# A change to a kernel

A Trainium2 kernel in Tile. Each change is traced through the code before it is run; then its result is given, and at the end why.

## The reference

~~~python
import numpy as np
import jax
import jax.numpy as jnp
def _softmax(x, axis=-1):
    return jax.nn.softmax(x, axis=axis)
def _gelu(x):
    return jax.nn.gelu(x, approximate=True)
def _silu(x):
    return jax.nn.silu(x)
def _sigmoid(x):
    return jax.nn.sigmoid(x)
def _layernorm(x, axis=-1, eps=1e-05):
    m = jnp.mean(x, axis=axis, keepdims=True)
    v = jnp.var(x, axis=axis, keepdims=True)
    return (x - m) / jnp.sqrt(v + eps)
def _scatter_add(tgt, idx, src, axis=0):
    return tgt.at[idx].add(src)
def _segment_sum(src, seg, n):
    return jax.ops.segment_sum(src, seg, n)
kernel_name = 'mk_gnn_ffn_d1_gnn_r8_190ec1'
def setup_inputs(seed: int=0):
    np.random.seed(seed)
    _w = jnp.asarray
    def _rec_inputs():
        import jax
        import jax.numpy as jnp
        _gk = jax.random.key(seed)
        x = -0.0002117 + 1 * jax.random.normal(jax.random.fold_in(_gk, 1), (12500, 256), jnp.float32)
        _s = jax.random.randint(jax.random.fold_in(_gk, 2), (100000,), 0, 12500, jnp.int32)
        _d = jax.random.randint(jax.random.fold_in(_gk, 3), (100000,), 0, 12500, jnp.int32)
        _loop = jnp.arange(12500, dtype=jnp.int32)
        src = jnp.concatenate([_s, _d, _loop])
        dst = jnp.concatenate([_d, _s, _loop])
        _o = jnp.argsort(dst, stable=True)
        src = src[_o]
        dst = dst[_o]
        edge_weight = jax.random.uniform(jax.random.fold_in(_gk, 12), (212500,), jnp.float32, 0.0, 1)
        return (x, src, dst, edge_weight)
    x, src, dst, edge_weight = _rec_inputs()
    def _L0_gnn_setup():
        import jax, jax.numpy as jnp
        import numpy as np
        N = 12500
        E = 400000
        F = 256
        EPS = 1e-05
        def _spmm_plus_eye(rows, cols, vals, X):
            msgs = vals[:, None] * X[cols]
            agg = jax.ops.segment_sum(msgs, rows, num_segments=N)
            return agg + X
        def _batchnorm_relu(x, gamma, beta):
            mean = jnp.mean(x, axis=0)
            var = jnp.mean(jnp.square(x - mean), axis=0)
            xn = (x - mean) * jax.lax.rsqrt(var + EPS)
            return jax.nn.relu(xn * gamma + beta)
        key = jax.random.key(seed)
        k1, k2, k3, k4, k5, k6 = jax.random.split(key, 6)
        stdv = 1.0 / np.sqrt(F)
        return {'feature': jax.random.normal(k1, (N, F), dtype=jnp.float32), 'rows': jax.random.randint(k2, (E,), 0, N, dtype=jnp.int32), 'cols': jax.random.randint(k3, (E,), 0, N, dtype=jnp.int32), 'vals': jax.random.uniform(k4, (E,), dtype=jnp.float32), 'W1': jax.random.uniform(k5, (F, F), jnp.float32, -stdv, stdv), 'W2': jax.random.uniform(k6, (F, F), jnp.float32, -stdv, stdv), 'gamma': jnp.ones((F,), jnp.float32), 'beta': jnp.zeros((F,), jnp.float32)}
    _L0_gnn_all = _L0_gnn_setup()
    _L0_gnn_in = {k: v for k, v in _L0_gnn_all.items() if k in ('W1', 'W2', 'gamma', 'beta')}
    del _L0_gnn_all
    def _L0_ffn_setup():
        import jax, jax.numpy as jnp
        import numpy as np
        NUM_EXPERTS = 8
        TOP_K = 2
        B, S, D = (8, 1024, 256)
        def _moe(tokens, router_w, w1, b1, w2, b2):
            N = tokens.shape[0]
            E = router_w.shape[0]
            logits = tokens.astype(jnp.float32) @ router_w.astype(jnp.float32).T
            probs = jax.nn.softmax(logits, axis=-1)
            rw, re = jax.lax.top_k(probs, TOP_K)
            if TOP_K > 1:
                rw = rw / jnp.maximum(rw.sum(-1, keepdims=True), 1e-12)
            rw = rw.astype(tokens.dtype)
            combine = jnp.zeros((N, E), tokens.dtype).at[jnp.arange(N)[:, None], re].set(rw)
            out = tokens
            for e in range(E):
                h = jax.nn.gelu(tokens @ w1[e] + b1[e], approximate=False)
                y = h @ w2[e] + b2[e]
                out = out + combine[:, e:e + 1] * y
            return out
        key = jax.random.key(seed)
        ks = jax.random.split(key, 4)
        scale = 1.0 / np.sqrt(D).astype(np.float32)
        return {'input_embeddings': jax.random.normal(ks[0], (B, S, D), jnp.float32), 'router_w': jax.random.normal(ks[1], (NUM_EXPERTS, D), jnp.float32) * scale, 'w1': jax.random.normal(ks[2], (NUM_EXPERTS, D, D), jnp.float32) * scale, 'b1': jnp.zeros((NUM_EXPERTS, D), jnp.float32), 'w2': jax.random.normal(ks[3], (NUM_EXPERTS, D, D), jnp.float32) * scale, 'b2': jnp.zeros((NUM_EXPERTS, D), jnp.float32)}
    _L0_ffn_all = _L0_ffn_setup()
    _L0_ffn_in = {k: v for k, v in _L0_ffn_all.items() if k in ('router_w', 'w1', 'b1', 'w2', 'b2')}
    del _L0_ffn_all
    return {'x': x, 'src': src, 'dst': dst, 'edge_weight': edge_weight, 'L0_gnn_W1': _L0_gnn_in['W1'], 'L0_gnn_W2': _L0_gnn_in['W2'], 'L0_gnn_gamma': _L0_gnn_in['gamma'], 'L0_gnn_beta': _L0_gnn_in['beta'], 'L0_ffn_router_w': _L0_ffn_in['router_w'], 'L0_ffn_w1': _L0_ffn_in['w1'], 'L0_ffn_b1': _L0_ffn_in['b1'], 'L0_ffn_w2': _L0_ffn_in['w2'], 'L0_ffn_b2': _L0_ffn_in['b2']}
def reference(x, src, dst, edge_weight, L0_gnn_W1, L0_gnn_W2, L0_gnn_gamma, L0_gnn_beta, L0_ffn_router_w, L0_ffn_w1, L0_ffn_b1, L0_ffn_w2, L0_ffn_b2):
    import jax
    import jax.numpy as jnp
    def _L0_gnn_ref(feature, rows, cols, vals, W1, W2, gamma, beta):
        import jax, jax.numpy as jnp
        import numpy as np
        N = 12500
        E = 400000
        F = 256
        EPS = 1e-05
        def _spmm_plus_eye(rows, cols, vals, X):
            msgs = vals[:, None] * X[cols]
            agg = jax.ops.segment_sum(msgs, rows, num_segments=N)
            return agg + X
        def _batchnorm_relu(x, gamma, beta):
            mean = jnp.mean(x, axis=0)
            var = jnp.mean(jnp.square(x - mean), axis=0)
            xn = (x - mean) * jax.lax.rsqrt(var + EPS)
            return jax.nn.relu(xn * gamma + beta)
        support = feature @ W1
        out = _spmm_plus_eye(rows, cols, vals, support)
        out = _batchnorm_relu(out, gamma, beta)
        out = _spmm_plus_eye(rows, cols, vals, out @ W2)
        return out
    def _L0_ffn_ref(input_embeddings, router_w, w1, b1, w2, b2):
        import jax, jax.numpy as jnp
        import numpy as np
        NUM_EXPERTS = 8
        TOP_K = 2
        B, S, D = (8, 1024, 256)
        def _moe(tokens, router_w, w1, b1, w2, b2):
            N = tokens.shape[0]
            E = router_w.shape[0]
            logits = tokens.astype(jnp.float32) @ router_w.astype(jnp.float32).T
            probs = jax.nn.softmax(logits, axis=-1)
            rw, re = jax.lax.top_k(probs, TOP_K)
            if TOP_K > 1:
                rw = rw / jnp.maximum(rw.sum(-1, keepdims=True), 1e-12)
            rw = rw.astype(tokens.dtype)
            combine = jnp.zeros((N, E), tokens.dtype).at[jnp.arange(N)[:, None], re].set(rw)
            out = tokens
            for e in range(E):
                h = jax.nn.gelu(tokens @ w1[e] + b1[e], approximate=False)
                y = h @ w2[e] + b2[e]
                out = out + combine[:, e:e + 1] * y
            return out
        b, s, d = input_embeddings.shape
        tokens = input_embeddings.reshape(b * s, d)
        return _moe(tokens, router_w, w1, b1, w2, b2).reshape(b, s, d)
    x = x + _L0_gnn_ref(_layernorm(x, axis=-1), src, dst, edge_weight, L0_gnn_W1, L0_gnn_W2, L0_gnn_gamma, L0_gnn_beta)
    x = x + _L0_ffn_ref(_layernorm(x, axis=-1)[None], L0_ffn_router_w, L0_ffn_w1, L0_ffn_b1, L0_ffn_w2, L0_ffn_b2)[0]
    return x
_drawn_inputs = setup_inputs
def setup_inputs(seed=0):
    import zlib
    import numpy as np
    out = dict(_drawn_inputs(seed))
    spreads = {'L0_gnn_gamma': (1.0, 0.2),
     'L0_gnn_beta': (0.0, 0.1),
     'L0_ffn_b1': (0.0, 0.675),
     'L0_ffn_b2': (0.0, 0.457)}
    factors = {}
    for name, (base, spread) in spreads.items():
        noise = np.random.default_rng([zlib.crc32(name.encode()), seed]).standard_normal(out[name].shape)
        drawn = base * np.exp(spread * noise) if base else spread * noise
        out[name] = jnp.asarray(drawn.astype(out[name].dtype))
    for name, factor in factors.items():
        out[name] = (out[name] * factor).astype(out[name].dtype)
    return out
~~~

## The kernel

This version passes the check below. Parts that the changes do not touch are left out, as marked.

~~~python
from contextlib import ExitStack
import concourse.bass as bass
import concourse.tile as tile
from concourse import mybir
from concourse.bass import ds
from concourse.masks import make_identity
from concourse._compat import with_exitstack
F32 = mybir.dt.float32
BF16 = mybir.dt.bfloat16
I32 = mybir.dt.int32
U16 = mybir.dt.uint16
AF = mybir.ActivationFunctionType
ALU = mybir.AluOpType
AX = mybir.AxisListType
PSUM = bass.MemoryType.PSUM
DRAM = bass.MemoryType.DRAM
P = 128
# ... lines 18 to 36 left out
):
    nc = tc.nc
    N, F = x.shape
    E = src.shape[0]
    NX = router_w.shape[0]
    KF = F // P
    NT = (N + P - 1) // P
    LAST = N - (NT - 1) * P
    G = 4
    groups = [(g, min(G, NT - g)) for g in range(0, NT, G)]
    EC = E // P
# ... lines 48 to 56 stand in the diff
    def rows(t):
        return LAST if t == NT - 1 else P
    cpool = ctx.enter_context(tc.tile_pool(name="const", bufs=1))
    accp = ctx.enter_context(tc.tile_pool(name="accp", bufs=1))
    dpool = ctx.enter_context(tc.tile_pool(name="dram", bufs=1, space=DRAM))
    class List:
        def __init__(self, name, slots, edges, down=False, joint=False):
            self.name, self.size, self.down, self.joint = name, slots * P * P, down, joint
            share = edges / E
            self.mean = (E - N) * share / N
            if joint:
                self.quads = [self.quad(g0, n) for g0, n in groups]
                self.WB = max(q[3] for q in self.quads)
            else:
                self.WB = self.blocks(0)
            self.NSB = int(N * share + 3 * (N * share) ** 0.5) // P + 2
            self.NEXT = NT * (1 + joint)
            self.NOV = self.size // P + self.NEXT
            self.OC = (self.NOV + P - 1) // P
            self.FRONT = P * joint
            self.PAD = (max(self.WB, self.NSB) + 1) * P
            self.edges = dpool.tile([self.FRONT + self.size + self.PAD, 3], I32, name=f"list{name}")
            self.ovrow = dpool.tile([P * self.OC, 2], I32, name=f"ovrow{name}")
            self.ovrel = dpool.tile([P * self.OC, 1], F32, name=f"ovrel{name}")
            self.NS = len(groups) if joint else NT
            self.starts = cpool.tile([1, self.NS + 1], I32, name=f"starts{name}")
            self.selfs = cpool.tile([1, 2], I32, name=f"selfs{name}")
            self.nover = cpool.tile([1, 1], I32, name=f"nover{name}")
        def blocks(self, t):
            mean = self.mean * rows(t)
            return int((mean + 2.5 * mean ** 0.5 + P - 1) // P)
        def quad(self, g0, n):
            tiles = list(range(g0, g0 + n))
            if self.down:
                tiles.reverse()
            lo, hi, a = [], [], 0.0
            for t in tiles:
                b = a + self.mean * rows(t)
                lo.append(max(0, int((a - 3.2 * a ** 0.5) // P)))
                hi.append(int((b + 3.2 * b ** 0.5 + P - 1) // P))
# ... lines 97 to 104 stand in the diff
    iota_all = cpool.tile([P, G * P], F32, name="iota_all")
    nc.gpsimd.iota(iota_all, pattern=[[1, G * P]], base=0, channel_multiplier=0,
                   allow_small_or_imprecise_dtypes=True)
    iota_row = iota_all[:, :P]
# ... lines 109 to 119 left out
    wg2 = cpool.tile([P, KF, F], F32, name="wg2")
    gam = cpool.tile([P, KF], F32, name="gam")
    bet = cpool.tile([P, KF], F32, name="bet")
    acc = accp.tile([P, NT, F], F32, name="acc")
    acc_flat = acc.rearrange("p t f -> p (t f)")
    accT = acc.rearrange("p t (k c) -> p k t c", k=KF)
    tab1 = dpool.tile([N, F], F32, name="tab1")
# ... lines 127 to 141 left out
    def layernorm(pool, z, y, n):
        mv = pool.tile([P, G, 2], F32, name="mv")
        for c in range(n):
            st = pool.tile([P, nc.vector.BN_STATS_DIM], F32, name="bnst")
            nc.vector.bn_stats(st, y[:, c, :])
            nc.vector.bn_aggr(mv[:, c, :], st)
        rstd = pool.tile([P, G], F32, name="rstd")
# ... lines 149 to 162 left out
    def beyond(lst, table):
        with tc.tile_pool(name="ovp", bufs=1) as op, \
                tc.tile_pool(name="ps_v", bufs=1, space=PSUM) as pso:
# ... lines 166 to 194 left out
        at = pool.tile([P, 2, n], I32, name=f"sat{n}")
# ... lines 196 to 201 left out
    def self_beyond(lst):
        with tc.tile_pool(name="slp", bufs=1) as op, \
                tc.tile_pool(name="ps_v", bufs=1, space=PSUM) as pso:
            n = nc.values_load(lst.selfs[0:1, 0:1], min_val=0, max_val=E // P + 1)
            with tc.For_i(0, n, 1):
                at = nc.values_load(lst.selfs[0:1, 1:2], engines=(mybir.EngineType.SP,), min_val=0,
                                    max_val=lst.FRONT + lst.size)
                win = op.tile([P, 1, 3], I32, name="win")
                nc.sync.dma_start(win[:, 0, :], lst.edges[ds(at, P), :])
                rt = self_rows(op, win, 1)
                ps = pso.tile([P, NT], F32, name="ps")
                self_block(op, rt[:, 0, :], rt[:, 1, :], win[:, 0, 2:3].bitcast(F32), ps, True, True)
                nc.vector.tensor_tensor(selfw, selfw, ps, op=ALU.add)
                nc.vector.tensor_single_scalar(lst.selfs[:, 1:2], lst.selfs[:, 1:2], P, op=ALU.add)
    def window(pool, lst, t):
        nb = lst.blocks(t)
        if t % 14 == 0:
            m = min(14, NT - t)
            _, at = nc.values_load_multi_w_load_instructions(
# ... lines 221 to 227 left out
    WB = LM.WB
    def spmm(pools, lst, table, turn, beside=None):
        wp, gp, slp, psg = pools
# ... lines 231 to 237 left out
        def prepare(k):
# ... lines 239 to 241 left out
            if j == 0:
                ready(t)
                rel = wp.tile([P, WB], F32, name="rel")
                nb = lst.blocks(t)
# ... lines 246 to 265 left out
        at = 0
# ... lines 267 to 280 left out
    def spmm4(pools, lst, table, turn, beside=None):
        rp, wp, gp, slp, psg, ring = pools
# ... lines 283 to 285 left out
        def load(q):
            if q >= len(groups) or q in raws:
                return
            nb = lst.quads[q][3]
            if q % 14 == 0:
                m = min(14, len(groups) - q)
                _, lst.at = nc.values_load_multi_w_load_instructions(
                    lst.starts[0:1, q:q + m], engines=(mybir.EngineType.SP,), min_val=0,
                    max_val=lst.FRONT + lst.size)
            raw = rp.tile([WQ, P, 3], I32, name="raw")
            nc.sync.dma_start(raw[:nb], lst.edges[ds(lst.at[q % 14], nb * P), :]
                              .rearrange("(b p) r -> b p r", p=P))
            raws[q] = raw
        def turned(q):
            if q >= len(groups) or q in wins:
                return
            nb = lst.quads[q][3]
# ... lines 303 to 313 left out
        def prepare(k):
# ... lines 315 to 317 left out
            tiles, lo, hi, nb = lst.quads[q]
# ... lines 319 to 327 left out
        def step(k):
            q, b = todo[k]
            tiles, lo, hi, nb = lst.quads[q]
# ... lines 331 to 344 left out
            for t, l, h in zip(tiles, lo, hi):
# ... lines 346 to 360 left out
                if b == h - 1:
                    if not left:
                        m = min(2, g0 + len(tiles) - pair)
                        pend.append((k + LAG, lambda v=(pair, ps, m): turn.done(*v)))
        at = 0
        for q, (g0, n) in enumerate(groups):
            between = turn(g0)
            m = lst.quads[q][3]
            done = 0
            for i in range(m):
                while pend and pend[0][0] <= at:
                    pend.pop(0)[1]()
                step(at)
                at += 1
                while done * m < len(between) * (i + 1):
                    between[done]()
                    done += 1
                if beside:
# ... lines 379 to 387 stand in the diff
                stack.enter_context(tc.tile_pool(name="gat", bufs=12)),
                stack.enter_context(tc.tile_pool(name="sel", bufs=11)),
                stack.enter_context(tc.tile_pool(name="ps_g", bufs=2, space=PSUM)), ring)
    def pools_of(stack):
        return (stack.enter_context(tc.tile_pool(name="win", bufs=6)),
                stack.enter_context(tc.tile_pool(name="gat", bufs=12)),
                stack.enter_context(tc.tile_pool(name="sel", bufs=12)),
                stack.enter_context(tc.tile_pool(name="ps_g", bufs=2, space=PSUM)))
    first_product = ctx.enter_context(ExitStack())
    ep = first_product.enter_context(tc.tile_pool(name="edges", bufs=1))
    wg1 = ep.tile([P, KF, F], F32, name="wg1")
    recp = first_product.enter_context(tc.tile_pool(name="rec", bufs=2))
    SMAX = 4 * P
    smask = ep.tile([P, SMAX], U16, name="smask")
    sheld = ep.tile([P, SMAX], F32, name="sheld")
# ... lines 403 to 409 stand in the diff
        return 0.1 + 0.00104 * n
    def size(ap):
        n = 1
        for d in ap.shape[1:]:
            n *= d
        return n
    def shaped(t, at, ap):
# ... lines 417 to 420 left out
        return t.rearrange(f"p ({' '.join(names)}) -> p {' '.join(names)}",
                           **dict(zip(names, ap.shape[1:])))
    class Part:
        def __init__(self, name, slots, c0, sign):
            self.name, self.n, self.c0, self.sign = name, slots, c0, sign
            self.keys = [ep.tile([P, P, slots], F32, name=f"key{name}{i}") for i in range(2)]
            self.wts = ep.tile([P, P, slots], F32, name=f"wts{name}")
            self.row = ep.tile([P, slots * P], I32, name=f"row{name}")
            self.mask = ep.tile([P, slots * P // 2], U16, name=f"mask{name}")
            self.held = ep.tile([P, slots * P // 2], F32, name=f"held{name}")
# ... lines 431 to 436 stand in the diff
            flat = "p c s -> p (c s)"
            to_w = self.wts.rearrange(flat)
            to_d = self.keys[1].rearrange(flat).bitcast(I32)
            n = min(EC - self.c0, self.n * P)
            if n < self.n * P:
                nc.vector.memset(self.row[:, n:], NT * P)
                nc.vector.memset(to_d[:, n:], 0)
                nc.vector.memset(to_w[:, n:], 0.0)
            for q, to, of in zip(queues, (self.row, to_d, to_w), (src, dst, edge_weight)):
                q.dma_start(to[:, :n],
                            of[:EC * P].rearrange("(p c) -> p c", p=P)[:, self.c0:self.c0 + n])
                if n < self.n * P and REST:
                    q.dma_start(to[:REST, n:n + 1], of[EC * P:E].rearrange("(p c) -> p c", c=1))
        def make_keys(self):
            flat = "p c s -> p (c s)"
            n = self.n * P
            k0, k1 = (k.rearrange(flat) for k in self.keys)
            t, d = k0.bitcast(I32), k1.bitcast(I32)
            nc.vector.tensor_tensor(t, self.row, d, op=ALU.is_equal)
            yield cost(n)
            nc.vector.tensor_single_scalar(t, t, 14, op=ALU.logical_shift_left)
            yield cost(n)
            nc.vector.tensor_tensor(self.row, self.row, t, op=ALU.bitwise_or)
            yield cost(n)
            nc.vector.tensor_scalar(t, self.row, 14, KEY, op0=ALU.logical_shift_left,
                                    op1=ALU.bitwise_or)
            yield cost(n)
            nc.vector.tensor_tensor(d, d, t, op=ALU.bitwise_or)
            yield cost(n)
# ... lines 466 to 471 stand in the diff
                                 bias=thr[:, t:t + 1], accum_out=less[:, t:t + 1])
        def counted(self, ring):
            nc.vector.memset(less[:, 0:1], float(self.n * P))
            pc = ring.tile([P, 4, P], F32, name="pt")[:, 0, :NT + 2]
            nc.tensor.matmul(pc, ones, less, start=True, stop=True)
            yield 1.0
            nc.vector.tensor_scalar(self.lt, pc, -0.5, 0.5 * self.n * P * P, op0=ALU.mult,
                                    op1=ALU.add)
            yield 0.3
    def exchange(p, views):
        at, todo = 0, []
        for (ka, kb), (oa, ob), (wa, wb) in zip(views(p.keys[p.cur]), views(p.keys[1 - p.cur]),
                                                views(p.wts)):
            todo.append((ka, kb, oa, ob, wa, wb, shaped(p.mask, at, ka), shaped(p.held, at, ka)))
            at += size(ka)
# ... lines 487 to 493 stand in the diff
                nc.scalar.copy(k2, kb)
                moved.append((ka, k2, oa, ob, wa, wb, m, h, w2))
                at += size(ka)
# ... lines 497 to 502 left out
        for ka, kb, oa, ob, wa, wb, m, h, w2 in todo:
            c = cost(size(ka))
            if not p.beside:
# ... lines 506 to 528 left out
    def runs(items, most=4):
        out = []
        for it in items:
            if out and out[-1][2] < most:
                first, step, m = out[-1]
# ... lines 534 to 543 left out
    def exchange_slots(prs):
        for pa, pb in sorted({(a[0].name, b[0].name) for a, b in prs}):
            mine = [(a, b) for a, b in prs if (a[0].name, b[0].name) == (pa, pb)]
            qa, qb = mine[0][0][0], mine[0][1][0]
            for f, d, m in runs([(a[1], b[1]) for a, b in mine]):
                ka, kb = every(qa.keys[qa.cur], f[0], d[0], m), every(qb.keys[qb.cur], f[1], d[1], m)
                wa, wb = every(qa.wts, f[0], d[0], m), every(qb.wts, f[1], d[1], m)
                mk, h, kh = shaped(smask, 0, ka), shaped(sheld, 0, ka), shaped(skhel, 0, ka)
                c = cost(size(ka))
                nc.scalar.copy(h, wa)
                nc.vector.tensor_copy(kh, ka)
                yield c
                nc.vector.tensor_tensor(mk, ka, kb, op=ALU.is_gt)
                yield c
                nc.vector.tensor_tensor(ka, ka, kb, op=ALU.min)
                yield c
                nc.vector.tensor_tensor(kb, kh, kb, op=ALU.max)
                yield c
                nc.vector.copy_predicated(wa, mk, wb)
                yield 2 * c
                nc.vector.copy_predicated(wb, mk, h)
                yield 2 * c
    def slot_step(where, j, low):
        prs = []
        for i in range(len(where)):
            if i >> j & 1:
                continue
            a, b = where[i], where[i + (1 << j)]
            if a is not None and b is not None:
                prs.append((a, b))
            elif (a is None) != (b is None):
                one = a if b is None else b
                where[i], where[i + (1 << j)] = (None, one) if low(i) else (one, None)
        return prs
    def swap(p, ring, negate=None):
        for word, t in ((0, p.keys[p.cur]), (1, p.wts)):
            for b in range(0, p.n, 4):
                n = min(4, p.n - b)
                pt = ring.tile([P, 4, P], F32, name="pt")
                for s in range(n):
                    nc.tensor.transpose(pt[:, s, :], t[:, :, b + s], ident)
                pt, to = pt[:, :n, :].rearrange("p s c -> p c s"), t[:, :, b:b + n]
                if negate is None or word:
                    nc.scalar.copy(to, pt)
                else:
                    for view, scale in negate(b, n):
                        nc.scalar.activation(view(to), view(pt), AF.Copy, scale=scale)
# ... lines 591 to 607 left out
    def row_to_slot(b, n):
        parts = []
# ... lines 610 to 614 left out
    def slot_signs(flip):
        def parts(b, n):
# ... lines 617 to 623 left out
    SWAP = 5.0
    def network(p, ring):
# ... lines 626 to 632 left out
        where, top = p.where, (p.n - 1).bit_length()
        for k in range(LG + 1, 2 * LG + top + 1):
            r = k - 2 * LG
            if r < 0:
                swap(p, ring, row_bits(k - LG - 1))
            elif r == 0:
                swap(p, ring, row_to_slot)
            else:
                swap(p, ring, slot_signs({where[i] for i in range(1 << top) if where[i] is not None
                                          and ((i >> (r - 1)) ^ (i >> r if r < top else 0)) & 1}))
            yield SWAP
            for j in reversed(range(r)):
                prs = slot_step(where, j, lambda i: r < top and i >> r & 1)
                yield from exchange_slots([((p, a), (p, b)) for a, b in prs])
                yield "step"
            for j in reversed(range(min(LG, k - LG))):
                yield from exchange(p, bit(j))
                yield "step"
            swap(p, ring)
            yield SWAP
# ... lines 653 to 677 stand in the diff
            t = p.keys[1 - p.cur].bitcast(I32)[:, :, s]
            rec = recp.tile([P, P, 3], I32, name="rec")
            nc.scalar.copy(rec[:, :, 2].bitcast(F32), p.wts[:, :, s])
            nc.vector.tensor_scalar(t, k, 14, 2 * SELF - 1, op0=ALU.logical_shift_right,
                                    op1=ALU.bitwise_and)
            yield cost(P)
            if lst.joint:
                nc.vector.tensor_scalar(rec[:, :, 0], k, SELF - 1, KEY, op0=ALU.bitwise_and,
                                        op1=ALU.bitwise_or)
            else:
                nc.vector.tensor_single_scalar(rec[:, :, 0], k, SELF - 1, op=ALU.bitwise_and)
            yield cost(P)
            nc.vector.tensor_copy(rec[:, :, 1].bitcast(F32), t)
            a = lst.FRONT + i * P * P
            nc.scalar.dma_start(lst.edges[a:a + P * P, :]
                                .rearrange("(p c) r -> p c r", p=P), rec)
            yield cost(P)
    begin = ep.tile([P, NT], F32, name="begin")
    total = ep.tile([P, NT], F32, name="total")
    sb = ep.tile([1, 2], F32, name="sb")
    exi = ep.tile([P, 2 * NT], I32, name="exi")
# ... lines 699 to 705 stand in the diff
    def begins(lst, lt):
        if lst.down:
            nc.vector.tensor_scalar(begin, lt[:, 1:NT + 1], -1.0, float(lst.FRONT + lst.size),
                                    op0=ALU.mult, op1=ALU.add)
            nc.vector.memset(sb[:, 1:2], float(lst.FRONT))
        else:
            nc.vector.tensor_single_scalar(begin, lt[:, :NT], float(lst.FRONT), op=ALU.add)
            nc.vector.tensor_single_scalar(sb[:, 1:2], lt[0:1, NT + 1:], float(lst.FRONT),
                                           op=ALU.add)
        yield 0.4
        if lst.joint:
            first = [q[0][0] for q in lst.quads]
            nc.vector.tensor_copy(lst.starts[:, :WHOLE], begin[0:1, first[0]:WHOLE * G:G])
            if WHOLE < len(groups):
                nc.vector.tensor_copy(lst.starts[:, WHOLE:WHOLE + 1], begin[0:1, first[-1]:first[-1] + 1])
# ... lines 721 to 724 left out
        nc.vector.tensor_scalar(sb[:, 0:1], lt[0:1, NT + 1:], -1.0,
# ... lines 726 to 746 left out
    def beyond_quads(lst):
        lo, hi = cap[:, :NT], cap[:, NT:]
        ends = ojunk[:, :NT]
        yield 0.1
        for t0, t1, step, q in [(c, WHOLE * G, G, 0) for c in range(G)] + \
                [(t, t + 1, 1, len(groups) - 1) for t in range(WHOLE * G, NT)]:
            tiles, l, h, _ = lst.quads[q]
# ... lines 754 to 762 left out
        nc.vector.tensor_tensor(lo, lo, ends, op=ALU.min)
        nc.vector.tensor_tensor(hi, hi, begin, op=ALU.max)
# ... lines 765 to 773 left out
    def offsets(lst):
# ... lines 775 to 789 left out
        OC = lst.OC
# ... lines 791 to 814 left out
    def self_weights(lst, pool, pairs, psl):
        at = nc.values_load(lst.starts[0:1, lst.NS:], engines=(mybir.EngineType.SP,), min_val=0,
                            max_val=lst.FRONT + lst.size)
        win = pool.tile([P, lst.NSB, 3], I32, name=f"swin{lst.name}")
        nc.sync.dma_start(win, lst.edges[ds(at, lst.NSB * P), :].rearrange("(p b) r -> p b r", p=P))
        yield SWAP
        ps = psl.tile([P, NT], F32, name="psl")
        rt = self_rows(pool, win, lst.NSB)
        yield 0.8
        for b in range(lst.NSB):
            self_block(pairs, rt[:, 0, b:b + 1], rt[:, 1, b:b + 1], win[:, b, 2:3].bitcast(F32), ps,
                       b == 0, b == lst.NSB - 1)
            yield 0.7
        nc.vector.tensor_tensor(selfw, selfw, ps, op=ALU.add)
        yield 0.3
    class Beside:
        def __init__(self, *gens):
            self.gens, self.spent, self.allowed = list(gens), 0.0, 0.0
        def give(self, us):
            self.allowed += us
            while self.gens and self.spent < self.allowed:
                for c in self.gens[0]:
                    if c != "step":
                        self.spent += c
                        if self.spent >= self.allowed:
                            break
                else:
                    self.gens.pop(0)
        def rest(self):
            for g in self.gens:
# ... lines 845 to 852 stand in the diff
    ringb = first_product.enter_context(tc.tile_pool(name="ps_b", bufs=2, space=PSUM))
# ... lines 854 to 872 stand in the diff
                nc.scalar.dma_start(l.edges[:l.FRONT, :], zero[:, :3])
        nc.gpsimd.iota(par, pattern=[[0, 2]], base=0, channel_multiplier=1)
        nc.vector.tensor_single_scalar(par[:, 1:2], par[:, 0:1], 1, op=ALU.bitwise_and)
        nc.vector.tensor_copy(sgn, par[:, 1:2])
        nc.vector.tensor_scalar(sgn, sgn, -2.0, 1.0, op0=ALU.mult, op1=ALU.add)
        nc.gpsimd.iota(thr, pattern=[[-P, NT + 2]], base=0, channel_multiplier=0,
                       allow_small_or_imprecise_dtypes=True)
        nc.vector.tensor_single_scalar(thr, thr, 0.5, op=ALU.add)
# ... lines 881 to 886 stand in the diff
            nc.vector.tensor_single_scalar(mean[:, a:b], mean[:, a:b], -1.0 / F, op=ALU.mult)
# ... lines 888 to 894 stand in the diff
        def ln_scale(t):
            nc.scalar.activation(acc[:, t, :], acc[:, t, :], AF.Identity, bias=shift[:, t:t + 1],
# ... lines 897 to 962 stand in the diff
        tp = stack.enter_context(tc.tile_pool(name="aggT", bufs=2))
        pst = stack.enter_context(tc.tile_pool(name="ps_t", bufs=1, space=PSUM))
        pso = stack.enter_context(tc.tile_pool(name="ps_o", bufs=1, space=PSUM))
        aggs, owns = {}, {}
        def own_rows(g0):
            n = min(G, NT - g0)
            own = tp.tile([P, G, F], F32, name="own")
            if g0 + n == NT and LAST < P:
                nc.vector.memset(own[:, n - 1, :], 0.0)
            load_rows(nc.sync, own, tab1, g0, n)
            owns[g0] = own
        def added(t, ps, m):
            agg = ap_.tile([P, 2, F], F32, name="agg")
            nc.vector.tensor_tensor(agg[:, :m, :], ps[:, :m, :], acc[:, t:t + m, :], op=ALU.add)
            for i in range(m):
                aggs[t + i] = agg[:, i, :]
        def project1(g0):
# ... lines 980 to 983 left out
            def begin():
                for k in range(KF):
                    pts.append(pst.tile([P, G * P], F32, name=f"pt{k}"))
                aT.append(tp.tile([P, KF, G * P], F32, name="aT", bufs=1))
            def tr(c):
                agg = aggs[g0 + c]
                nc.vector.scalar_tensor_tensor(agg, owns[g0][:, c, :], selfw[:, g0 + c:g0 + c + 1],
                                               agg, op0=ALU.mult, op1=ALU.add)
# ... lines 992 to 996 left out
            def mm(j):
# ... lines 998 to 1004 left out
                nc.vector.bn_stats(stats[:, j, g0 // G, :], po[:, :V])
            steps.append(begin)
            for c in range(n):
                steps.append(lambda c=c: tr(c))
            for k in range(KF):
                steps.append(lambda k=k: ev(k))
# ... lines 1011 to 1029 stand in the diff
                return []
            if g0 == G:
# ... lines 1032 to 1038 stand in the diff
    first_product.close()
    mp = ctx.enter_context(tc.tile_pool(name="moe_w", bufs=1))
    w1s = mp.tile([P, NX, KF, F], F32, name="w1s")
    nc.scalar.dma_start(w1s, w1.rearrange("e (k p) n -> p e k n", p=P))
    w2s = mp.tile([P, NX, KF, F], F32, name="w2s")
# ... lines 1044 to 1046 left out
    b2s = mp.tile([P, NX, F], F32, name="b2s")
    nc.scalar.dma_start(b2s, b2.rearrange("(o e) f -> o e f", o=1).to_broadcast([P, NX, F]))
    rws = mp.tile([NX, F], F32, name="rws")
# ... lines 1050 to 1053 left out
    with tc.tile_pool(name="bn1", bufs=1) as b1p, \
            tc.tile_pool(name="ps_b", bufs=4, space=PSUM) as psb, tc.manual_schedule():
# ... lines 1056 to 1079 left out
    with ExitStack() as stack, tc.manual_schedule():
        pools = pools_of(stack)
# ... lines 1082 to 1084 left out
        pst = stack.enter_context(tc.tile_pool(name="ps_t", bufs=1, space=PSUM))
# ... lines 1086 to 1113 left out
        def experts(g0):
# ... lines 1115 to 1135 left out
            def route():
# ... lines 1137 to 1146 left out
                pb = small("pb", NX)
# ... lines 1148 to 1157 left out
                for i in range(2):
                    top = tot if i == 0 else small("top")
# ... lines 1160 to 1163 left out
                    first = small("first")
# ... lines 1165 to 1190 left out
            def down(e, c0):
                m = min(2, n - c0)
                py = psy.tile([P, 2, F], F32, name="py")
# ... lines 1194 to 1236 left out
def kernel(**inputs):
# ... lines 1238 to 1244 left out
    for name in _INS:
        a = _np.ascontiguousarray(inputs[name])
        arrays[f"in_{name}_dram"] = a
        args.append(nc.dram_tensor(f"in_{name}_dram", a.shape, _mybir.dt.from_np(a.dtype), kind="ExternalInput").ap())
    for i, (shape, dtype) in enumerate(_OUTS):
        dt = _mybir.dt.from_np(_np.dtype(dtype))
        args.append(nc.dram_tensor(f"out_{i}_dram", shape, dt, kind="ExternalOutput").ap())
# ... lines 1252 to 1256 left out
~~~

## The check

Each version is built for the chip and then run in the instruction-level simulator with its race detector on. The run must end, and the outputs must be finite and agree with the reference within bounds. A version can fail by a data race, a semaphore race, a deadlock, NaN or inf, wrong values, a read of memory that it has not written, or a refusal by the build. The simulator fills memory that was never written with NaN and refuses most reads of bytes that still belong to an earlier tile. Tile gives a tile its slot at its first write; tiles of one tag take their slots in the order in which the code first writes them, while other ready work may be reordered; a deadlock over slots is found when the kernel is built.

## Change 1, to the kernel above

~~~diff
--- before.py
+++ after.py
@@ -48,9 +48,9 @@
     REST = E - EC * P
     LG = P.bit_length() - 1
     NB = (EC + (REST > 0) + P - 1) // P
-    NBB = 1 << (NB.bit_length() - 1)
-    NBA = NB - NBB
-    assert 0 < NBA and NBA * P <= EC
+    LAST_TWO = NB // 3
+    SLOTS = [(NB - 2 * LAST_TWO) // 2, (NB - 2 * LAST_TWO + 1) // 2, LAST_TWO, LAST_TWO]
+    assert SLOTS[0] > 1 and (NB - 1) * P <= EC
     KEY = 0x20000000
     SELF = 1 << 14
     assert NT * P < SELF
@@ -97,8 +97,8 @@
                 a = b
             nb = int((a + 3.0 * a ** 0.5 + P - 1) // P)
             return tiles, lo, [min(h, nb) for h in hi], nb
-    LA = List("a", NBA, NBA * P * P, down=True, joint=True)
-    LB = List("b", NBB, E - NBA * P * P, joint=True)
+    lists = [List(name, n, min(n * P * P, E - sum(SLOTS[:i]) * P * P), down=i in (1, 2), joint=True)
+             for i, (name, n) in enumerate(zip("abcd", SLOTS))]
     LM = List("m", NB, E)
     ident = cpool.tile([P, P], F32, name="ident")
     make_identity(nc, ident)
@@ -379,9 +379,9 @@
                     beside()
         for _, f in pend:
             f()
-    WQ = max(LA.WB, LB.WB)
+    WQ = max(lst.WB for lst in lists)
     SELW = max(sum(l <= b < h for l, h in zip(lo, hi))
-               for lst in (LA, LB) for _, lo, hi, nb in lst.quads for b in range(nb))
+               for lst in lists for _, lo, hi, nb in lst.quads for b in range(nb))
     def pools4_of(stack, ring):
         return (stack.enter_context(tc.tile_pool(name="raw", bufs=2)),
                 stack.enter_context(tc.tile_pool(name="win", bufs=2)),
@@ -403,7 +403,7 @@
     skhel = ep.tile([P, SMAX], F32, name="skhel")
     thr = ep.tile([P, NT + 2], F32, name="thr")
     less = ep.tile([P, NT + 2], F32, name="less")
-    junk = ep.tile([P, NBB * P], BF16, name="junk")
+    junk = ep.tile([P, max(SLOTS) * P], BF16, name="junk")
     sgn = ep.tile([P, 1], F32, name="sgn")
     par = ep.tile([P, 2], I32, name="par")
     def cost(n):
@@ -431,6 +431,7 @@
             self.lt = ep.tile([P, NT + 2], F32, name=f"lt{name}")
             self.cur = 0
             self.beside = None
+            self.keyed = False
             top = (slots - 1).bit_length()
             self.where = list(range(slots)) + [None] * ((1 << top) - slots)
         def load(self, queues):
@@ -466,6 +467,7 @@
             nc.vector.tensor_scalar(k0, k1, sgn, self.sign, op0=ALU.mult, op1=ALU.mult)
             yield cost(n)
             nc.vector.tensor_copy(self.row.bitcast(F32), self.row)
+            self.keyed = True
             yield cost(n)
         def count(self, t):
             nc.scalar.activation(junk[:, :self.n * P], self.row.bitcast(F32), AF.Sign,
@@ -487,7 +489,7 @@
         p.cur = 1 - p.cur
         if p.beside:
             names = ("opk", "opw", "oph")
-            ops = [p.beside.tile([P, p.n * P // 2], F32, name=n) for n in names]
+            ops = [p.beside.tile([P, max(SLOTS) * P // 2], F32, name=n) for n in names]
             at, moved = 0, []
             for ka, kb, oa, ob, wa, wb, m, h in todo:
                 k2, w2, h = (shaped(t, at, ka) for t in ops)
@@ -653,25 +655,29 @@
             for j in reversed(range(LG)):
                 yield from exchange(p, bit(j))
                 yield "step"
-    def merge(pb, pa, ring, where):
-        n = len(pb.where)
-        where += [(pb, s) for s in pb.where] + [None if s is None else (pa, s) for s in pa.where]
-        where += [None] * (2 * n - len(where))
-        swap(pa, ring, lambda b, n: [(lambda t: t, -1.0)])
-        yield SWAP
-        swap(pb, ring)
-        yield SWAP
+    def merge(first, second, turned, ring, where):
+        half = 1 << (max(len(first), len(second)) - 1).bit_length()
+        where += [None] * (half - len(first)) + first + second + [None] * (half - len(second))
+        parts = []
+        for p, _ in first + second:
+            if p not in parts:
+                parts.append(p)
+        for p in parts:
+            swap(p, ring, (lambda b, n: [(lambda t: t, -1.0)]) if p in turned else None)
+            yield SWAP
         for j in reversed(range(len(where).bit_length() - 1)):
-            yield from exchange_slots(slot_step(where, j, lambda i: True))
+            yield from exchange_slots(slot_step(where, j, lambda i: False))
         for j in reversed(range(LG)):
-            for p in (pa, pb):
+            for p in parts:
                 yield from exchange(p, bit(j))
-        for p in (pa, pb):
+        for p in parts:
             swap(p, ring)
             yield SWAP
         for j in reversed(range(LG)):
-            for p in (pa, pb):
+            for p in parts:
                 yield from exchange(p, bit(j))
+    def in_order(where):
+        return [w for w in where if w is not None]
     def decode(lst, order):
         for i, (p, s) in enumerate(order):
             k = p.keys[p.cur].bitcast(I32)[:, :, s]
@@ -699,7 +705,7 @@
     cap, ext, oend, off, step_, ones_t, ojunk = (
         ep.tile([P, 2 * NT], F32, name=n)
         for n in ("cap", "ext", "oend", "off", "step_", "ones_t", "ojunk"))
-    OCX = max(lst.OC for lst in (LA, LB, LM))
+    OCX = max(lst.OC for lst in (*lists, LM))
     WHOLE = NT // G
     oix, ot, oo = (ep.tile([P, OCX], F32, name=n) for n in ("oix", "ot", "oo"))
     ovi = ep.tile([P, OCX, 2], I32, name="ovi")
@@ -845,8 +851,13 @@
                 for _ in g:
                     pass
             self.gens = []
-    pa = Part("a", NBA, 0, -1.0)
-    pb = Part("b", NBB, NBA * P, 1.0)
+    parts = [Part(lst.name, n, sum(SLOTS[:i]) * P, -1.0 if lst.down else 1.0)
+             for i, (lst, n) in enumerate(zip(lists, SLOTS))]
+    def listed(i):
+        p, lst = parts[i], lists[i]
+        yield from p.counted(ringb)
+        yield from begins(lst, p.lt)
+        yield from decode(lst, [(p, s) for s in in_order(p.where)])
     slp = first_product.enter_context(tc.tile_pool(name="selfp", bufs=1))
     sap = first_product.enter_context(tc.tile_pool(name="selfs", bufs=2))
     psl = first_product.enter_context(tc.tile_pool(name="ps_l", bufs=1, space=PSUM))
@@ -854,19 +865,20 @@
     pools = pools4_of(first_product, ringb)
     with ExitStack() as stack, tc.tile_pool(name="ln", bufs=1) as lp, tc.manual_schedule():
         ringa = stack.enter_context(tc.tile_pool(name="ps_a", bufs=3, space=PSUM))
-        pa.load((nc.sync, nc.scalar, nc.sync))
+        parts[0].load((nc.sync, nc.scalar, nc.sync))
         if LAST < P:
             nc.vector.memset(acc[:, NT - 1, :], 0.0)
-        pb.load((nc.scalar, nc.scalar, nc.scalar))
+        for p in parts[1:]:
+            p.load((nc.scalar, nc.scalar, nc.scalar))
         for g0, n in groups:
             load_rows(nc.sync, acc[:, g0:g0 + n, :], x, g0, n)
         nc.sync.dma_start(wg1, gnn_w1.rearrange("(k p) n -> p k n", p=P))
         nc.sync.dma_start(wg2, gnn_w2.rearrange("(k p) n -> p k n", p=P))
         nc.sync.dma_start(gam, gamma.rearrange("(k p) -> p k", p=P))
         nc.sync.dma_start(bet, beta.rearrange("(k p) -> p k", p=P))
-        zero = lp.tile([P, max(l.PAD for l in (LA, LB, LM)) * 3 // P], I32, name="zero")
+        zero = lp.tile([P, max(l.PAD for l in (*lists, LM)) * 3 // P], I32, name="zero")
         nc.gpsimd.memset(zero, 0)
-        for l in (LA, LB, LM):
+        for l in (*lists, LM):
             nc.scalar.dma_start(l.edges[l.FRONT + l.size:, :].rearrange("(p b) r -> p (b r)", p=P),
                                 zero[:, :l.PAD * 3 // P])
             if l.FRONT:
@@ -881,6 +893,8 @@
         nc.vector.memset(thr[:, NT + 1:], 0.5 - SELF)
         lnj = lp.tile([P, F], F32, name="lnj")
         mean, rstd, shift = (lp.tile([P, NT], F32, name=n) for n in ("mean", "rstd", "shift"))
+        TA = NT * 3 // 8
+        lnv = lp.tile([P, NT - TA, 2], F32, name="lnv")
         def ln_sum(t):
             nc.scalar.activation(lnj, acc[:, t, :], AF.Identity, accum_out=mean[:, t:t + 1])
         def ln_mean(a, b):
@@ -888,7 +902,13 @@
         def ln_square(t):
             nc.scalar.activation(lnj, acc[:, t, :], AF.Square, bias=mean[:, t:t + 1],
                                  accum_out=rstd[:, t:t + 1])
+        def ln_stats(t):
+            st = lp.tile([P, nc.vector.BN_STATS_DIM], F32, name="lnst")
+            nc.vector.bn_stats(st, acc[:, t, :])
+            nc.vector.bn_aggr(lnv[:, t - TA, :], st)
         def ln_rstd():
+            nc.vector.tensor_single_scalar(mean[:, TA:], lnv[:, :, 0], -1.0, op=ALU.mult)
+            nc.vector.tensor_single_scalar(rstd[:, TA:], lnv[:, :, 1], float(F), op=ALU.mult)
             nc.scalar.activation(rstd, rstd, AF.Sqrt, bias=eps, scale=1.0 / F)
             nc.vector.reciprocal(rstd, rstd)
             nc.vector.tensor_tensor(shift, mean, rstd, op=ALU.mult)
@@ -897,66 +917,69 @@
                                  scale=rstd[:, t:t + 1])
         def ln_store(g0, n):
             store_rows(nc.sync, tab1, acc[:, g0:g0 + n, :], g0, n)
-        side = []
-        half = NT // 2
-        for a, b in ((0, half), (half, NT)):
-            side += [lambda t=t: ln_sum(t) for t in range(a, b)]
-            side.append(lambda a=a, b=b: ln_mean(a, b))
-            side += [lambda t=t: ln_square(t) for t in range(a, b)]
+        side = [lambda t=t: ln_sum(t) for t in range(TA)]
+        side.append(lambda: ln_mean(0, TA))
+        side += [lambda t=t: ln_square(t) for t in range(TA)]
+        for i, t in enumerate(range(TA, NT)):
+            side.insert(i * (len(side) - 1) // (NT - TA), lambda t=t: ln_stats(t))
         side.append(ln_rstd)
         for g0, n in groups:
             side += [lambda t=t: ln_scale(t) for t in range(g0, g0 + n)]
             side.append(lambda g0=g0, n=n: ln_store(g0, n))
-        side += [lambda t=t: pa.count(t) for t in range(1, NT + 2)]
-        top = (NBA - 1).bit_length()
+        side += [lambda t=t: parts[0].count(t) for t in range(1, NT + 2)]
+        top = (SLOTS[0] - 1).bit_length()
         steps = (2 * LG + top) * (2 * LG + top + 1) // 2
-        back = Beside(pb.make_keys(), network(pb, ringb))
-        for c in pa.make_keys():
+        work = [Beside(p.make_keys(), network(p, ringb)) for p in parts]
+        for c in parts[0].make_keys():
             pass
         at, done = 0, 0
-        for c in network(pa, ringa):
+        for c in network(parts[0], ringa):
             if c == SWAP:
-                back.give(4.0)
+                work[1].give(3.0)
             if c == "step":
                 at += 1
                 while done * steps < len(side) * at:
                     side[done]()
                     done += 1
-        for _ in pa.counted(ringa):
-            pass
-        for _ in begins(LA, pa.lt):
-            pass
-        for _ in decode(LA, [(pa, s) for s in pa.where if s is not None]):
+        for _ in listed(0):
             pass
         stack.close()
-        pb.beside = stack.enter_context(tc.tile_pool(name="ps_k", bufs=1, space=PSUM))
-        counts = [lambda t=t: pb.count(t) for t in range(1, NT + 2)]
-        every_ = [0]
-        def count_rest():
-            while counts:
-                counts.pop(0)()
-            yield 0.0
-        back.gens[:0] = [offsets(LA)]
-        back.gens += [count_rest(), pb.counted(ringb), begins(LB, pb.lt),
-                      decode(LB, [(pb, s) for s in pb.where]),
-                      offsets(LB), self_weights(LA, slp, sap, psl)]
-        def beside():
-            every_[0] += 1
-            if every_[0] % 5 == 0 and counts:
-                counts.pop(0)()
-            back.give(1.05)
+        beside_ps = stack.enter_context(tc.tile_pool(name="ps_k", bufs=1, space=PSUM))
+        for p in parts[1:]:
+            p.beside = beside_ps
         def turn(g0):
             return []
         def added_first(t, ps, m):
             nc.vector.tensor_tensor(acc[:, t:t + m, :], ps[:, :m, :], acc[:, t:t + m, :], op=ALU.add)
         turn.done = added_first
-        spmm4(pools, LA, tab1, turn, beside)
-        back.rest()
-    pb.beside = None
-    self_beyond(LA)
-    self_beyond(LB)
-    beyond(LA, tab1)
-    beyond(LB, tab1)
+        RATE = (1.1, 1.05, 0.95)
+        for i in range(3):
+            counts = [lambda t=t: parts[i + 1].count(t) for t in range(1, NT + 2)]
+            turns = [0]
+            blocks = sum(q[3] for q in lists[i].quads)
+            def count_rest():
+                while counts:
+                    counts.pop(0)()
+                yield 0.0
+            now = work[i + 1]
+            now.gens[:0] = [offsets(lists[i])]
+            now.gens += [count_rest(), listed(i + 1)]
+            if i == 2:
+                now.gens += [offsets(lists[3])] + [self_weights(lst, slp, sap, psl)
+                                                   for lst in lists[:3]]
+            def beside():
+                turns[0] += 1
+                if counts and parts[i + 1].keyed and turns[0] * (NT + 1) * 5 > (NT + 1 - len(counts)) * blocks * 4:
+                    counts.pop(0)()
+                now.give(RATE[i])
+            spmm4(pools, lists[i], tab1, turn, beside)
+            now.rest()
+    for p in parts:
+        p.beside = None
+    for lst in lists:
+        self_beyond(lst)
+    for lst in lists:
+        beyond(lst, tab1)
     stats = accp.tile([P, KF, len(groups), nc.vector.BN_STATS_DIM], F32, name="stats")
     with ExitStack() as stack, tc.manual_schedule():
         ap_ = stack.enter_context(tc.tile_pool(name="agg", bufs=3))
@@ -1011,19 +1034,26 @@
             for j in range(KF):
                 steps.append(lambda j=j: mm(j))
             return steps
-        where = []
-        def merged():
-            nc.vector.tensor_tensor(pb.lt, pb.lt, pa.lt, op=ALU.add)
-            yield 0.3
-            yield from begins(LM, pb.lt)
+        low, high, where = [], [], []
+        def merges():
+            pa, pb, pc, pd = parts
+            first, second, third, fourth = (in_order([s if s is None else (p, s) for s in p.where])
+                                            for p in parts)
+            yield from merge(first, second, (pa,), ringb, low)
+            yield from merge(third, fourth, (pc,), ringb, high)
+            yield from merge(in_order(low), in_order(high), (pa, pb), ringb, where)
+            for p in parts[1:]:
+                nc.vector.tensor_tensor(pa.lt, pa.lt, p.lt, op=ALU.add)
+            yield 0.7
+            yield from begins(LM, pa.lt)
             yield from offsets(LM)
-            yield from decode(LM, [w for w in where if w is not None])
-        back = Beside(merge(pb, pa, ringb, where), merged())
-        selfb = Beside(self_weights(LB, slp, sap, psl))
+            yield from decode(LM, in_order(where))
+        back = Beside(merges())
+        selfb = Beside(self_weights(lists[3], slp, sap, psl))
         def beside():
             selfb.give(1.0)
             if not selfb.gens:
-                back.give(0.5)
+                back.give(0.55)
         def turn(g0):
             own_rows(g0)
             if not g0:
@@ -1032,7 +1062,7 @@
                 selfb.rest()
             return project1(g0 - G)
         turn.done = added
-        spmm4(pools, LB, tab1, turn, beside)
+        spmm4(pools, lists[3], tab1, turn, beside)
         back.rest()
         for s in project1(groups[-1][0]):
             s()
~~~

### Trace

Step 1. Hunks in order.
- Slot constants become `SLOTS`; two joint lists become four (`lists`), plus `LM`.
- `WQ`, `SELW`, `junk`, `OCX` and the zero padding follow the four lists.
- `Part` gains `keyed`; the `ps_k` tiles `opk/opw/oph` take `max(SLOTS)*P//2` elements.
- `merge` takes two ordered slot lists, pads with None at both ends, and flips `low` to False.
- Layernorm sends tiles from `TA` on through bn_stats into `lnv`, with temporary `lnst`.
- The side list, three accumulation passes with `work[i + 1]` beside them, `listed`, and `merges` replace the old two-list flow.

Step 2. Constants. E=212500, EC=1660, REST=20, NB=(1661+127)//128=13, LAST_TWO=4, SLOTS=[2,3,4,4]. The assert holds: 12*128=1536 <= 1660. List edges are 32768, 49152, 65536 and 65044. Parts start at columns 0, 256, 640 and 1152. Part d loads n=min(508,512)=508, memsets columns 508..511, then puts 20 values in column 508. Only d has padding, and d is ascending, so the down formula `-lt + FRONT + size` meets only full lists b and c.

Step 3. Do directions agree between list and part? `-1.0 if lst.down else 1.0` gives a:+, b:-, c:-, d:+. The decode masks after shifting by 14 keep 15 bits, so a sign bit does not matter. They agree.

Step 4. Is the input of each merge bitonic now that None moves high? None acts as +inf, so the sequence must fall and then rise. Part a is ascending in key; negated it falls in -key, and b rises in -key. c, negated, falls in key, and d rises. The final merge negates `(pa, pb)`: low then falls in key while high rises. All three fit `[None] + first + second + [None]`.

Step 5. Run slots by hand. Merge a,b: half=4, where=[N,N,a0,a1,b0,b1,b2,N]. j=2 leaves [b0,b1,a0,a1,N,N,b2,N] with exchange (a0,b2). j=1 exchanges (b0,a0),(b1,a1) and moves b2 to 4. j=0 exchanges (b0,b1),(a0,a1). Order: b0,b1,a0,a1,b2. Merge c,d uses eight slots without None. Final: half=8, three leading None. j=3 has (b0,c3),(b1,d0),(a0,d1),(a1,d2),(b2,d3); c0..c2 move down. j=2 has (c0,b1),(c1,a0),(c2,a1),(b0,b2),(c3,d3). j=1 and j=0 continue, ending c0,c1,c2,b0,b1,a0,a1,b2,d0,d1,d2,c3,d3. Thirteen slots, each once; strides within a pair of parts are positive. `in_order(low)` is evaluated only when the third merge is reached, after `where +=` filled it in place. The smask width of 4*P suffices for `most=4`.

Step 6. Networks with 2 and 3 slots. n=3: r=1 turns [0,1,2,N] into [0,1,N,2]; r=2 gives exchange (1,2), then [0,1,2,N]. n=2: top=1, r=1 flips slot 1. The view builders in `slot_signs` and `row_to_slot` are partly left out; their handling of n=2 and n=3 is unseen.

Step 7. Side work. steps=15*16/2=120, and stage k contributes k steps, so all of `side` is emitted at the last one. TA=36. ln_stats fills `lnv` 0..61; all inserts precede `side.append(ln_rstd)`. Inserts do not reorder sum, mean and square. `mean` from TA is -mean and `rstd` is var*F, matching the Sqrt scale 1/F. Every column of both tiles is written before the Sqrt reads them.

Step 8. Shared `less`, `begin`, `cap`. Is any overwritten early? Counts for part i+1 wait for `parts[i + 1].keyed`, set after the row conversion is issued. The preceding `listed` has finished because `now.rest()` drains it. `begin` of list i is read by `offsets(lists[i])`, placed first in `now.gens[:0]`, before the next `begins`. At i=2 `offsets(lists[3])` follows `listed(3)`. `merges` updates `pa.lt` only after every list was begun. Closures over i and counts run inside their own trip. Closed.

Step 9. Can setting `p.beside` between yields break part b's suspended exchange? `if not p.beside` sits inside the loop after `todo` is formed. b gets 16 gifts of 3.0 at the printed swaps, so it may be stopped mid-exchange. The old code switched `pb.beside` at the same kind of point, but that alone is no proof. Lines 506 to 528 are left out, so this stays open.

Step 10. Space. PSUM: ps_b 2, ps_l 1, ps_g 2, ps_a 3 makes 8; later ps_k has three one-bank names, 1 KiB each in place of 2 KiB. SBUF: slot storage is still 13 slots. Two more `lt` cost about 800 bytes, lnv 496, and small starts tiles a few hundred; junk gives back 1024, and WQ falls from about 41 to 21, shrinking windows. swin: 18+25+33+33 blocks of 12 bytes is 1308 against 1260. Growth is small or negative.

Step 11. The accumulation ring: shorter lists close pairs sooner. ps_g has 2 buffers; evacuation is delayed by `k + LAG`. List a has mean 2.467 per row, 316 per tile, quad nb=(1263+106+127)//128=11. Pair 1 closes at block 5, pair 2 at block 10. The next quad's pairs open at steps 11 and 11+(631-80)//128=15. For the read that frees the slot to be issued first, the third pair therefore needs 5+LAG<=11 and the fourth 10+LAG<=15, so LAG at most 5. The old smallest list allowed about 12. Were LAG larger, a first write would be issued before the read freeing its slot, which can become a cycle under the manual order. LAG is in a line left out. List b allows 7. No printed line shows a value above 5.

Step 12. Late consumers. selfw receives lists 0..2 inside the i=2 trip, drained by `now.rest()`, and list d through `selfb` in the last pass. `self_beyond` and `beyond` cover all four lists. Tag sat33 serves c and then d with all c reads issued earlier. `p.beside` is cleared before the merges, after the pool closes.

Step 13. Weighing. No printed line fails. The riskiest new access is the merge of unequal padded lists, closed by the slot run of step 5 and the signs of step 4. Remaining doubts are the unseen LAG against list a's bound of 5, and the unseen exchange body on the switch of `beside`. The forecast is a pass, with a slot deadlock as the leading alternative.

Verdict before the run: it passes the check (chance of passing: 74 in 100).

### Result

The version passed the check. It also gave the right result on a Trainium2 chip.

## Why change 1 passed

A near version gave wrong values:

~~~text
output 0 (12500, 256): relative error 1.754e-01 (under 2e-2 is asked for); farthest at (535, 241): 2.14825701713562 for 18.323169708251953
~~~

From that version to this one:

~~~diff
--- before.py
+++ after.py
@@ -432,4 +432,5 @@
             self.cur = 0
             self.beside = None
+            self.keyed = False
             top = (slots - 1).bit_length()
             self.where = list(range(slots)) + [None] * ((1 << top) - slots)
@@ -467,4 +468,5 @@
             yield cost(n)
             nc.vector.tensor_copy(self.row.bitcast(F32), self.row)
+            self.keyed = True
             yield cost(n)
         def count(self, t):
@@ -968,5 +970,5 @@
             def beside():
                 turns[0] += 1
-                if counts and turns[0] * (NT + 1) * 5 > (NT + 1 - len(counts)) * blocks * 4:
+                if counts and parts[i + 1].keyed and turns[0] * (NT + 1) * 5 > (NT + 1 - len(counts)) * blocks * 4:
                     counts.pop(0)()
                 now.give(RATE[i])
~~~

The place most easily broken is the row count beside the accumulation. `count` reads `self.row.bitcast(F32)`, yet the row holds integers until `make_keys` issues `nc.vector.tensor_copy(self.row.bitcast(F32), self.row)`.

Parts c and d get no work before their own pass. With n=512, six yields of 0.632, about 3.8, precede that copy, after the `offsets` work. `RATE` gives 1.05 or 0.95 per turn.

In the near version the test at turn 1 is `turns[0] * (NT + 1) * 5 > 0`, true at once, and the pop stands before `now.give`. Tile keeps the order in which the code issues conflicting accesses, so that count correctly precedes the conversion and reads raw integers as floats near zero. Adding `thr` (-127.5 for t=1) makes every sign negative, so all rows count as below 128. `lt`, and from it `begin` and `starts`, are then wrong but finite. The farthest error, row 535, lies in tile 4; that one of its early counts caused it is likely.

`parts[i + 1].keyed`, set after the copy is issued, holds counts back, and `count_rest` follows the network and issues the rest. Part b had sixteen gifts of 3.0 at the printed swaps, against six yields of 0.499, about 3.0, before its copy. The rule comes from the code.

The trace in hindsight. The forecast was right. Step 8 decided it: counts "wait for `parts[i + 1].keyed`, set after the row conversion is issued". It did not run turn 1, where the ungated test is already true. Recounted: 11 blocks per full quad of list a, LAG bounds 5, 7 and about 12, 120 steps, 1308 against 1260 bytes, and the thirteen-slot order. Steps 6, 9 and 11 leaned on left-out lines. The pass settles that no slot deadlock arises from LAG and that switching `p.beside` mid-network does not spoil the result.

To carry over. When paced side work reads a buffer that a suspended generator converts in place, compute the first turn at which the reader can be issued and compare it with the yields before the conversion; Tile orders conflicting accesses as issued and cannot supply the intended order.
